# A change to a kernel

A Trainium2 kernel in raw Bass. Each change is traced through the code before it is run; then its result is given, and at the end why.

## The inputs

From the reference program:

~~~python
kernel_name = 'mk_lm_tower_d2_tok_ids256_r4_82a087'
~~~

The reference program's inputs, by name, type and shape:

~~~text
x: int32 [16, 128]
L0_tok_W: float32 [50257, 64]
L0_attn_Wq: float32 [64, 64]
L0_attn_Wk: float32 [64, 64]
L0_attn_Wv: float32 [64, 64]
L0_ffn_gamma: float32 [64]
L0_ffn_beta: float32 [64]
L0_ffn_Wr: float32 [64, 8]
L0_ffn_br: float32 [8]
L0_ffn_W1: float32 [8, 64, 128]
L0_ffn_b1: float32 [8, 128]
L0_ffn_W2: float32 [8, 128, 64]
L0_ffn_b2: float32 [8, 64]
L1_attn_Wq: float32 [64, 64]
L1_attn_bq: float32 [64]
L1_attn_Wk: float32 [64, 64]
L1_attn_bk: float32 [64]
L1_attn_Wv: float32 [64, 64]
L1_attn_bv: float32 [64]
L1_attn_Wg: float32 [64, 192]
L1_attn_bg: float32 [192]
L1_attn_input_bias: float32 [64]
L1_attn_norm_scale: float32 [64]
L1_ffn_route_id: int32 [64]
L1_ffn_Wi: float32 [128, 64]
L1_ffn_bi: float32 [128]
L1_ffn_Wr: float32 [2, 16, 128, 128]
L1_ffn_br: float32 [2, 16, 128]
L1_ffn_Ws: float32 [2, 1, 128, 128]
L1_ffn_bs: float32 [2, 1, 128]
L1_ffn_Wo: float32 [64, 128]
L1_ffn_bo: float32 [64]
~~~

## The kernel

This version passes the check below. Parts that the changes do not touch are left out, as marked.

~~~python
from contextlib import ExitStack
import numpy as np
import concourse.bass as bass
from concourse import mybir
P = 128
B = 16
D = 64
HALVES = 2
Q = 4
BQ = B // Q
PQ = BQ // HALVES
C = BQ * D
E = 8
HID = 128
NE1 = 16
L1 = 2
GROUPS = 64
GT = B * P // GROUPS
GQ = GROUPS // Q
STEP = 4
PARTS = 3
LEVELS = 7
EPS = 1e-5
SCALE = D ** -0.5
MASKED = 1e10
ALU = mybir.AluOpType
ACT = mybir.ActivationFunctionType
# ... lines 28 to 30 left out
AX = mybir.AxisListType
C_ID = 0
C_CAUSAL = C_ID + P
C_TIE = C_CAUSAL + P
C_RANK = C_TIE + E * E
C_POS = C_RANK + E
C_HALF = C_POS + D
C_POW = C_HALF + HALVES
C_ROW = C_POW + BQ
C_SUM = C_ROW + 1
C_MASK = C_SUM + LEVELS * P
N_CONST = C_MASK + (LEVELS + 1) * P
U_BANKS = (2, 3, 4, 7)
(M_V0, M_F, M_I, M_Q, M_K, M_V, M_O) = range(7)
NM = 7
(K_GAMMA, K_BETA, K_BGI, K_IB, K_BGF, K_BQ, K_BK) = range(7)
NK = 7
R_BR = 0
R_NS = R_BR + E
R_BO = R_NS + D
R_BV = R_BO + D
R_BG = R_BV + D
NR = R_BG + D
W_WO = 0
W_B1 = W_WO + D
W_BI = W_B1 + E
NW = W_BI + 1
# ... lines 58 to 85 left out
def shape_constants_bf16():
    c = np.zeros((P, E + 1, P), np.float32)
    for e in range(E):
        for p in range(PARTS):
            c[p * E + e, e, :] = 1
    c[:, E, :] = np.eye(P)
    return c.reshape(P, (E + 1) * P).astype(mybir.dt.np(BF16))
def tower(nc, table, tokens, route, consts_d, pick_d, wqk_d, diag_d, wr_d, first_d, cols_d, rows_d, w2_d, hid_d, b2_d,
          routed_d, shared_d, bias_d, shared_bias_d, out):
    with ExitStack() as ctx:
        def sb(name, shape, dt=F32):
            return ctx.enter_context(nc.sbuf_tensor(name, shape, dt))
        def sem(name):
            return ctx.enter_context(nc.semaphore(name))
        psum = ctx.enter_context(nc.psum_tensor("psum", [P, 8, 512], F32))
# ... lines 101 to 104 left out
        GN = 4
# ... lines 106 to 112 left out
        def carve(n):
            taken[0] += n
            return early[:, taken[0] - n:taken[0]]
# ... lines 116 to 122 left out
        cols = sb("cols", [P, NK])
# ... lines 124 to 147 left out
        xT = norm[:, 1, :]
# ... lines 149 to 183 left out
        G = work[:, 0:4, :].rearrange("p (a n) (m c) -> p a (n m) c", a=2, c=C)
# ... lines 185 to 203 left out
        route_in = sem("route_in")
        slots_in = sem("slots_in")
        embed_in = [sem(f"embed_in{q}") for q in range(Q)]
        out_done = sem("out_done")
        diag_zeroed = sem("diag_zeroed")
        apart_zeroed = sem("apart_zeroed")
        nm_zeroed = sem("nm_zeroed")
        rows_zeroed = sem("rows_zeroed")
        level_zeroed = sem("level_zeroed")
        score_w_ps = sem("score_w_ps")
        score_w_ok = sem("score_w_ok")
        setup_ok = sem("setup_ok")
        ln_stats = [sem(f"ln_stats{n}") for n in range(4)]
        ln_rstd = [sem(f"ln_rstd{n}") for n in range(4)]
        ln_out = [sem(f"ln_out{n}") for n in range(4)]
        xT_ps = [sem(f"xT_ps{n}") for n in range(4)]
        xT_ok = [sem(f"xT_ok{n}") for n in range(4)]
        z_ps = sem("z_ps")
        z_ok = sem("z_ok")
        pick_in = sem("pick_in")
        bias_in = sem("bias_in")
        hot_ok = sem("hot_ok")
        v_ps = sem("v_ps")
        s_ps = sem("s_ps")
        s_masked = sem("s_masked")
        s_bias = sem("s_bias")
        prob_ok = sem("prob_ok")
        vs_ok = sem("vs_ok")
        av_ps = sem("av_ps")
        av_added = sem("av_added")
        logit_ps = sem("logit_ps")
# ... lines 235 to 238 left out
        wT_ok = sem("wT_ok")
# ... lines 240 to 289 left out
        out_ok = sem("out_ok")
        v_order = sem("v_order")
        g_order = sem("g_order")
        a_order = sem("a_order")
        def qs(q):
            return slice(q * C, (q + 1) * C)
        def G_of(q):
            return G_first if q == 0 else G[:, q % 2, :, :]
        def slots_of(q, g):
            W = L1 * HID
            if q < 2:
                return slots_a, (q * GQ + g) * W
            if q == 2:
                return (gone, g * W) if g < GN else (slots_b, g * W)
            return early, g * W
        def per_seq(ap, n=BQ, k=D):
            return ap.unsqueeze(2).to_broadcast([P, n, k])
        def repeated(ap, n, k):
            return ap.unsqueeze(1).to_broadcast([P, n, k])
        block = ctx.enter_context(nc.Block())
        @block.sync
        def _(sp):
            sp.dma_start(tok_sb[:, :], tokens).then_inc(tok_in, 16)
            sp.dma_start(wqk[:, :, :], wqk_d).then_inc(small_in, 16)
            sp.dma_start(consts[:, 0:C_SUM], consts_d[:, 0:C_SUM]).then_inc(consts_in, 16)
            sp.dma_start(rows[:, :], rows_d.partition_broadcast(P)).then_inc(small_in, 16)
            sp.wait_ge(diag_zeroed, 1)
            for n in range(HALVES):
                part = slice(n * D, (n + 1) * D)
                sp.dma_start(diag[part, :, part], diag_d).then_inc(diag_in, 16)
                sp.dma_start(router_w[part, n * E:(n + 1) * E], wr_d).then_inc(diag_in, 16)
                sp.dma_start(cols[part, :], cols_d).then_inc(diag_in, 16)
                sp.dma_start(first[part, :, :], first_d[:, 0:E]).then_inc(first_in, 16)
                sp.dma_start(wi[part, :], first_d[:, E]).then_inc(first_in, 16)
            sp.dma_start(w2, w2_d).then_inc(hid_in, 16)
            sp.dma_start(hidw[:, :], hid_d).then_inc(hid_in, 16)
            sp.dma_start(pick[:, :, :].rearrange("p e m -> p (e m)"), pick_d).then_inc(pick_in, 16)
            sp.wait_ge(rows_zeroed, 1)
            for n in range(BQ):
                sp.dma_start(b2[n * E:(n + 1) * E, n * D:(n + 1) * D], b2_d).then_inc(pick_in, 16)
            sp.dma_start(route_sb[:, :], route.partition_broadcast(P)).then_inc(route_in, 16)
            sp.dma_start(shared[:, :], shared_d).then_inc(slots_in, 16)
            sp.dma_start(routed[:, :], routed_d).then_inc(slots_in, 16)
            for n in range(PARTS):
                sp.dma_start(bias_rows[32 * n:32 * n + NE1, :], bias_d).then_inc(bias_in, 16)
            sp.dma_start(bias_sh[:, :], shared_bias_d.partition_broadcast(P)).then_inc(bias_in, 16)
            sp.dma_start(consts[:, C_SUM:], consts_d[:, C_SUM:]).then_inc(levels_in, 16)
            for q in range(Q):
                sp.wait_ge(out_ok, q + 1)
                sp.dma_start(out[q * BQ:(q + 1) * BQ].rearrange("b t d -> t b d"),
                             outs[:, qs(q)].rearrange("p (b d) -> p b d", b=BQ)).then_inc(out_done, 16)
            sp.wait_ge(out_done, 16 * Q)
        @block.gpsimd
        def _(gp):
            def power(n, q, scale, shift, src, wait, done):
                seqs = slice(q * BQ, (q + 1) * BQ)
                gp.wait_ge(*wait)
                nc.gpsimd.tensor_scalar(var[:, n, seqs], src, scale, shift, ALU.mult, ALU.add).then_inc(g_order, 1)
                count[0] += 1
                gp.wait_ge(g_order, count[0])
                nc.gpsimd.tensor_tensor(rstd[:, n, seqs], var[:, n, seqs], consts[:, C_POW:C_POW + BQ],
                                        ALU.pow).then_inc(done, 1)
# ... lines 352 to 365 left out
            def gather(q):
                for b in range(q * BQ, (q + 1) * BQ):
                    nc.gpsimd.indirect_dma_start(
                        out=h[:, b * D:(b + 1) * D], out_offset=None, in_=table,
                        in_offset=bass.IndirectOffsetOnAxis(ap=tok_sb[:, b:b + 1], axis=0),
                    ).then_inc(embed_in[q], 16)
# ... lines 372 to 396 left out
            W = L1 * HID
# ... lines 398 to 420 left out
            def mask_levels(q):
                gp.wait_ge(score_ok, q + 1)
                if q >= 2:
                    gp.wait_ge(u_ps, 4 * (q - 1))
                for n in range(3, LEVELS + 1):
                    mask = consts[:, C_MASK + n * P:C_MASK + (n + 1) * P]
                    last = nc.gpsimd.tensor_tensor(
                        level_s[:, q % 2, n, :].rearrange("p (b t) -> p b t", b=BQ),
                        score[:, q % 2, :].rearrange("p (b t) -> p b t", b=BQ),
                        repeated(mask, BQ, P), ALU.mult)
                last.then_inc(level_s_ok, 1)
            def out_factor(q):
                seqs = slice(q * BQ, (q + 1) * BQ)
                gp.wait_ge(rden_ok, 1)
                gp.wait_ge(ms_ok, q + 1)
                nc.gpsimd.tensor_tensor(var[:, 3, seqs], var[:, 3, seqs], rden2[:, seqs], ALU.mult).then_inc(g_order, 1)
                count[0] += 1
                power(4, q, 1.0 / D, 1e-8, var[:, 3, seqs], (g_order, count[0]), g_order)
                count[0] += 1
                gp.wait_ge(g_order, count[0])
                nc.gpsimd.tensor_tensor(factor[:, seqs], rstd[:, 4, seqs], rden[:, seqs], ALU.mult).then_inc(rms_ok, 1)
            for q in range(Q):
                gp.wait_ge(gates_read, q + 1)
                nc.gpsimd.tensor_scalar(li[:, qs(q)], li[:, qs(q)], -10.0, None, ALU.mult).then_inc(log_i_ok, 1)
            for q in range(Q):
                gp.wait_ge(scan_ok, q + 1)
                li3 = li[:, qs(q)].rearrange("p (b t) -> p b t", b=PQ)
                nc.gpsimd.tensor_tensor(li3, nm[:, q * PQ:(q + 1) * PQ, 1:P + 1], li3,
                                        ALU.subtract).then_inc(in_log_ok, 1)
# ... lines 450 to 458 left out
            out_factor(1)
            norm_power(3, 0)
            merge(2, GN, 4)
            out_factor(2)
            norm_power(3, 1)
            merge(2, GN + 4, 4)
            out_factor(3)
            norm_power(3, 2)
            norm_power(3, 3)
            merge(2, GN + 8, GQ - GN - 8)
            merge(3, 0, 8)
        @block.scalar
        def _(act):
            def copy_xT(n, q):
                act.wait_ge(xT_ps[n], q + 1)
                src = psum[:, q % 2, 0:C]
                if n == 3:
                    copy_apart(src, q, lambda o, i, part: nc.scalar.activation(o, i, ACT.Copy), xT_ok[3])
                elif n == 1:
                    def affine(o, i, part):
                        return nc.scalar.activation(o, i, ACT.Identity, bias=cols[part, K_BETA:K_BETA + 1],
                                                    scale=cols[part, K_GAMMA:K_GAMMA + 1])
                    affine(xT[:, qs(q)], src, slice(0, P))
                    copy_apart(src, q, affine, xT_ok[1])
                else:
                    nc.scalar.activation(xT[:, qs(q)], src, ACT.Copy).then_inc(xT_ok[n], 1)
            def copy_apart(src, q, copy, done):
                for n in range(HALVES):
                    part = slice(n * D, (n + 1) * D)
                    last = copy(apart[part, q, n, :], src[part], part)
                last.then_inc(done, 1)
            def copy_z(q):
                act.wait_ge(z_ps, q + 1)
                copy_apart(psum[:, 2, 0:C], q, lambda o, i, part: nc.scalar.activation(o, i, ACT.Copy), z_ok)
            def softmax_exp(q):
                act.wait_ge(s_bias, q + 1)
                if q >= 2:
                    act.wait_ge(av_ps, q - 1)
                for j in range(BQ):
                    k = q * BQ + j
                    last = nc.scalar.activation(prob[:, q % 2, j, :], sc[:, q % 2, j, :], ACT.Exp,
                                                bias=nbias[:, k:k + 1], scale=SCALE,
                                                accum_out=psums[:, k:k + 1])
                last.then_inc(prob_ok, 1)
            def normalise(n, q):
                act.wait_ge(ln_rstd[n], q + 1)
                for b in range(q * BQ, (q + 1) * BQ):
                    last = nc.scalar.activation(xn[:, b * D:(b + 1) * D], h[:, b * D:(b + 1) * D], ACT.Identity,
                                                bias=shift1[:, b:b + 1], scale=rstd[:, n, b:b + 1])
                last.then_inc(ln_out[n], 1)
            act.wait_ge(nm_zeroed, 1)
            nc.scalar.activation(nbias[:, 0:1], nm[:, 0, 0:1], ACT.Exp).then_inc(a_order, 1)
            act.wait_ge(diag_in, 16 * 6)
            act.wait_ge(apart_zeroed, 1)
            copy_xT(0, 0)
            copy_z(0)
            copy_xT(0, 1)
            copy_z(1)
            softmax_exp(0)
            copy_xT(0, 2)
            copy_z(2)
            softmax_exp(1)
            copy_xT(0, 3)
            normalise(1, 0)
            copy_z(3)
            softmax_exp(2)
            normalise(1, 1)
            copy_xT(1, 0)
            softmax_exp(3)
            def router_tanh(q):
                act.wait_ge(logit_off, q + 1)
                nc.scalar.activation(off[:, q % 2, :, :], off[:, q % 2, :, :], ACT.Tanh).then_inc(tanh_ok, 1)
            def copy_wT(q):
                act.wait_ge(wT_ps, q + 1)
                if q >= 2:
                    act.wait_ge(spread_ps, E * (q - 1))
                    act.wait_ge(y_ps, q - 1)
                nc.scalar.activation(wT_b[0:PARTS * E, q % 2, :], turned_w[0:PARTS * E, 0:512], ACT.Copy)
                nc.scalar.activation(wT_f[0:BQ * E, q % 2, :], psum[0:BQ * E, 1, C:C + P], ACT.Copy).then_inc(wT_ok, 1)
            def gelu(k):
                act.wait_ge(up_ps, k + 1)
                if k >= 4:
                    act.wait_ge(down_ps, k - 3)
                nc.scalar.activation(hid[:, k % 4, :], psum[:, 3 + k % 2, :], ACT.Gelu,
                                     bias=hidw[:, W_B1 + k % E:W_B1 + k % E + 1]).then_inc(up_ok, 1)
            def copy_yT(q):
                act.wait_ge(down_ps, E * (q + 1))
                if q >= 2:
                    act.wait_ge(y_ps, q - 1)
                nc.scalar.activation(yT[:, q % 2, :], psum[:, 7, 0:C], ACT.Copy).then_inc(yT_ok, 1)
            act.wait_ge(hid_in, 32)
            act.wait_ge(rows_zeroed, 1)
            gelu(0)
            gelu(1)
            router_tanh(0)
            copy_wT(0)
            copy_xT(1, 1)
            for k in range(2, Q * E):
                q, e = k // E, k % E
                gelu(k)
                if e == 4 and q + 2 < Q:
                    normalise(1, q + 2)
                if e == 1:
                    copy_wT(q)
                    if q + 1 < Q:
                        copy_xT(1, q + 1)
                if e == 3 and q >= 1:
                    copy_yT(q - 1)
                if e == 7 and q + 1 < Q:
                    router_tanh(q + 1)
            copy_yT(Q - 1)
            act.wait_ge(setup_ok, 1)
            def gates(q):
                act.wait_ge(gates_ps, q + 1)
                nc.scalar.activation(li[:, qs(q)], psum[:, 2 + q % 2 * 3, 0:C], ACT.Tanh, bias=cols2[:, 0:1],
                                     scale=0.1)
                nc.scalar.activation(sp[:, qs(q)], psum[:, 2 + q % 2 * 3, C:2 * C], ACT.Relu,
                                     bias=cols[:, K_BGF:K_BGF + 1])
                nc.scalar.activation(fs[:, qs(q)], psum[:, 2 + q % 2 * 3, C:2 * C], ACT.Abs,
                                     bias=cols[:, K_BGF:K_BGF + 1]).then_inc(a_order, 1)
                nc.scalar.activation(kT[:, qs(q)], psum[:, 3 + q % 2 * 3, 0:C], ACT.Identity, bias=cols2[:, 2:3],
                                     scale=SCALE).then_inc(gates_read, 1)
                act.wait_ge(a_order, q + 2)
                nc.scalar.activation(fs[:, qs(q)], fs[:, qs(q)], ACT.Tanh, scale=0.5).then_inc(tanh_f_ok, 1)
            def copy_score(q):
                act.wait_ge(score_ps, q + 1)
                if q == 0:
                    act.wait_ge(level_zeroed, 1)
                if q >= 2:
                    act.wait_ge(level_s_ok, q - 1)
                    act.wait_ge(u_ps, 4 * (q - 1))
                src = psum[:, 5 + q % 2, :].rearrange("p (b t) -> p b t", b=BQ)
                dst = level_s[:, q % 2, :, :].rearrange("p n (b t) -> p n b t", b=BQ)
                for n in range(3):
                    half = P >> (n + 1)
                    for s in range(0, P, 2 * half):
                        at = slice(s + half, s + 2 * half)
                        nc.scalar.activation(dst[s:s + half, n, :, at], src[s:s + half, :, at], ACT.Copy)
                nc.scalar.activation(score[:, q % 2, :], psum[:, 5 + q % 2, :], ACT.Copy).then_inc(score_ok, 1)
# ... lines 598 to 604 left out
            for q in range(Q):
                nc.scalar.activation(fs[:, qs(q)], fs[:, qs(q)], ACT.Ln, bias=half[:, 0:1],
                                     scale=0.5).then_inc(ln_f_ok, 1)
            act.wait_ge(vo_ok, Q)
            nc.scalar.activation(vo[:, :, P:2 * P], vo[:, :, P:2 * P], ACT.Sigmoid).then_inc(sig_ok, 1)
            def decays(q):
                act.wait_ge(expo_ok, q + 1)
                act.wait_ge(in_log_ok, q + 1)
                nc.scalar.activation(fs[:, qs(q)], phi[:, qs(q)], ACT.Exp)
                nc.scalar.activation(li[:, qs(q)], li[:, qs(q)], ACT.Exp).then_inc(decay_ok, 1)
            def copy_decays(q):
                act.wait_ge(decay_ps, q + 1)
                if q >= 2:
                    act.wait_ge(vi_ok, q - 1)
                nc.scalar.activation(phi_t[:, q, :], psum[:, 4, 0:C], ACT.Copy)
                nc.scalar.activation(iota_t[:, q % 2, :], psum[:, 4, C:2 * C], ACT.Copy).then_inc(decay_t, 1)
# ... lines 621 to 633 left out
            def squares(q):
                act.wait_ge(gated_ok, q + 1)
                for b in range(BQ):
                    last = nc.scalar.activation(sq[:, b * D:(b + 1) * D], gated[:, q % 2, b * D:(b + 1) * D],
                                                ACT.Square, accum_out=var[:, 3, q * BQ + b:q * BQ + b + 1])
                last.then_inc(ms_ok, 1)
# ... lines 640 to 662 left out
            def relu_first(q):
                act.wait_ge(f0_ps, q + 1)
                if q == 0:
                    act.wait_ge(u_read, 4 * (Q - 1))
                if q >= 2:
                    act.wait_ge(layer_ps[0], q - 1)
                nc.scalar.activation(f0[:, q % 2, :], psum[:, 2, :], ACT.Relu,
                                     bias=hidw[:, W_BI:W_BI + 1]).then_inc(f0_ok, 1)
            def copy_turned(n, q):
                act.wait_ge(turned_ps[n], q + 1)
                if q == 0 and n == 0:
                    act.wait_ge(u_read, 4 * Q)
                if q >= 2 and n == 0:
                    act.wait_ge(layer_ps[1], q - 1)
                if q >= 2 and n == 1:
                    act.wait_ge(fo_ps, q - 1)
                nc.scalar.activation((f1, f2)[n][:, q % 2, :], psum[:, 5 + n, :], ACT.Copy).then_inc(turned_ok[n], 1)
            relu_first(0)
            squares(Q - 1)
            copy_xT(3, 1)
            for i in range(Q + 1):
                if i + 1 < Q:
                    relu_first(i + 1)
                if i < Q:
                    copy_turned(0, i)
                if 0 <= i - 1 < Q:
                    copy_turned(1, i - 1)
                if i + 2 < Q:
                    copy_xT(3, i + 2)
        @block.tensor
        def _(pe):
            def transpose_x(n, q):
                pe.wait_ge(ln_out[n], q + 1)
                if q >= 2:
                    pe.wait_ge(xT_ok[n], q - 1)
                elif n >= 1:
                    pe.wait_ge(xT_ok[n - 1], Q - 1 + q)
                for b in range(PQ):
                    last = nc.tensor.transpose(psum[:, q % 2, b * P:(b + 1) * P],
                                               xn[:, q * C + b * P:q * C + (b + 1) * P], ident)
                last.then_inc(xT_ps[n], 1)
            pe.wait_ge(consts_in, 16)
            pe.wait_ge(small_in, 32)
            for n in range(HALVES):
                last = nc.tensor.matmul(psum[n * D:(n + 1) * D, 7, 0:D], wqk[:, 0, :], wqk[:, 1, :],
                                        start=True, stop=True)
            last.then_inc(score_w_ps, 1)
            def project(q):
                pe.wait_ge(xT_ok[0], q + 1)
                if q >= 1:
                    pe.wait_ge(z_ok, q)
                nc.tensor.matmul(psum[:, 2, 0:C], score_w[:, :], xT[:, qs(q)], start=True, stop=True).then_inc(z_ps, 1)
            def scores(q):
                pe.wait_ge(z_ok, q + 1)
                if q >= 2:
                    pe.wait_ge(s_masked, q - 1)
                for b in range(PQ):
                    last = nc.tensor.matmul(psum[:, 5 + q % 2, b * 2 * P:(b + 1) * 2 * P],
                                            xT[:, q * C + b * P:q * C + (b + 1) * P],
                                            apart[:, q, :, b * P:(b + 1) * P], start=True, stop=True)
                last.then_inc(s_ps, 1)
                if q >= 2:
                    pe.wait_ge(vs_ok, q - 1)
                for b in range(PQ):
                    last = nc.tensor.matmul(psum[:, 3 + q % 2, b * P:(b + 1) * P],
                                            xT[:, q * C + b * P:q * C + (b + 1) * P], diag[:, M_V0, :],
                                            start=True, stop=True)
                last.then_inc(v_ps, 1)
            def attend(q):
                pe.wait_ge(prob_ok, q + 1)
                pe.wait_ge(vs_ok, q + 1)
                if q >= 1:
                    pe.wait_ge(av_added, q)
                for b in range(PQ):
                    for n in range(HALVES):
                        at = slice(b * P + n * D, b * P + (n + 1) * D)
                        last = nc.tensor.matmul(psum[:, 7, at], prob[:, q % 2, b * HALVES + n, :],
                                                vs[:, q % 2, at], start=True, stop=True)
                last.then_inc(av_ps, 1)
# ... lines 742 to 749 left out
            def router(q):
                pe.wait_ge(xT_ok[1], q + 1)
                if q == 0:
                    pe.wait_ge(xT_ok[0], Q)
                else:
                    pe.wait_ge(wT_ok, q)
                for b in range(PQ):
                    last = nc.tensor.matmul(psum[:, 1, b * HALVES * E:(b + 1) * HALVES * E],
                                            xT[:, q * C + b * P:q * C + (b + 1) * P], router_w[:, :],
                                            start=True, stop=True)
                last.then_inc(logit_ps, 1)
            def turn_weights(q):
                pe.wait_ge(weights_ok, q + 1)
                for b in range(PQ):
                    for n in range(HALVES):
                        at = (n * PQ + b) * P
                        nc.tensor.transpose(turned_w[0:PARTS * E, at:at + P],
                                            wsplit[:, q % 2, b * HALVES + n, :, :].rearrange("p a e -> p (a e)"),
                                            ident_b)
                nc.tensor.transpose(psum[0:BQ * E, 1, C:C + P],
                                    wfull[:, q % 2, :, :].rearrange("p b e -> p (b e)"), ident).then_inc(wT_ps, 1)
            def up(k):
                if k < 2:
                    pe.wait_ge(first_in, 64)
                    pe.wait_ge(vs_ok, Q - 1 + k)
                if k % E == 0:
                    pe.wait_ge(xT_ok[1], k // E + 1)
                if k >= 2:
                    pe.wait_ge(up_ok, k - 1)
                nc.tensor.matmul(psum[:, 3 + k % 2, :], first[:, k % E, :],
                                 apart[:, k // E, :, :].rearrange("p h c -> p (h c)"),
                                 start=True, stop=True).then_inc(up_ps, 1)
            def spread(k):
                if k == 0:
                    pe.wait_ge(s_masked, Q)
                if k % E == 0:
                    pe.wait_ge(wT_ok, k // E + 1)
                if k >= 2:
                    pe.wait_ge(weigh_ok, k - 1)
                nc.tensor.matmul(psum[:, 5 + k % 2, :], pick[:, k % E, :], wT_b[:, k // E % 2, :],
                                 start=True, stop=True).then_inc(spread_ps, 1)
            def down(k):
                pe.wait_ge(weigh_ok, k + 1)
                if k == 0:
                    pe.wait_ge(av_added, Q)
                    pe.wait_ge(hid_in, 32)
                elif k % E == 0:
                    pe.wait_ge(yT_ok, k // E)
                e = k % E
                for n in range(HALVES):
                    last = nc.tensor.matmul(psum[n * D:(n + 1) * D, 7, 0:C],
                                            w2[:, e * D:(e + 1) * D],
                                            hid[:, k % 4, n * C:(n + 1) * C], start=e == 0, stop=e == E - 1)
                last.then_inc(down_ps, 1)
            def experts_out(q):
                pe.wait_ge(yT_ok, q + 1)
                if q >= 1:
                    pe.wait_ge(y_added, q)
                nc.tensor.matmul(psum[:, 2, 0:C], wT_f[:, q % 2, :], b2[:, :], start=True, stop=False,
                                 skip_group_check=True)
                for b in range(PQ):
                    last = nc.tensor.matmul(psum[:, 2, b * P:(b + 1) * P], yT[:, q % 2, b * P:(b + 1) * P], ident,
                                            start=False, stop=b == PQ - 1, skip_group_check=True)
                last.then_inc(y_ps, 1)
# ... lines 814 to 817 left out
            attend(Q - 1)
            up(1)
            pe.wait_ge(pick_in, 16 * (1 + BQ))
            turn_weights(0)
            pe.wait_ge(z_ok, Q)
            for k in range(Q * E + 2):
                q, e = k // E, k % E
                if k + 2 < Q * E:
                    up(k + 2)
                if k < Q * E:
                    spread(k)
                if k >= 2:
                    down(k - 2)
                if e == 0 and q + 1 < Q:
                    transpose_x(1, q + 1)
                if e == 2 and q + 1 < Q:
                    router(q + 1)
                if e == 3 and q >= 1:
                    experts_out(q - 1)
                if e == 7 and q + 1 < Q:
                    turn_weights(q + 1)
            experts_out(Q - 1)
            def gates(q):
                pe.wait_ge(xT_ok[2], q + 1)
                if q == 0:
                    pe.wait_ge(y_added, Q)
                    pe.wait_ge(up_ok, Q * E)
                    pe.wait_ge(weigh_ok, Q * E)
                    pe.wait_ge(yT_ok, Q)
                if q >= 2:
                    pe.wait_ge(gates_read, q - 1)
                for k, (bank, at) in zip((M_I, M_F, M_K), ((2, 0), (2, C), (3, 0))):
                    nc.tensor.matmul(psum[:, bank + q % 2 * 3, at:at + C], diag[:, k, :], xT[:, qs(q)],
                                     start=True, stop=True)
                if q >= 1:
                    pe.wait_ge(q_ok, q)
                last = nc.tensor.matmul(psum[:, 4, 0:C], diag[:, M_Q, :], xT[:, qs(q)], start=True, stop=True)
                last.then_inc(gates_ps, 1)
                if q >= 1:
                    pe.wait_ge(vo_ok, q)
                for b in range(PQ):
                    last = nc.tensor.matmul(psum[:, 7, b * 2 * P:(b + 1) * 2 * P],
                                            xT[:, q * C + b * P:q * C + (b + 1) * P],
                                            diag[:, M_V:M_O + 1, :].rearrange("p m c -> p (m c)"),
                                            start=True, stop=True)
                last.then_inc(vo_ps, 1)
            def score(q):
                pe.wait_ge(gates_read, q + 1)
                pe.wait_ge(q_ok, q + 1)
                if q < 2:
                    pe.wait_ge(gates_read, Q)
                else:
                    pe.wait_ge(score_ok, q - 1)
                for b in range(PQ):
                    last = nc.tensor.matmul(psum[:, 5 + q % 2, b * 2 * P:(b + 1) * 2 * P],
                                            kT[:, q * C + b * P:q * C + (b + 1) * P],
                                            apart[:, q, :, b * P:(b + 1) * P], start=True, stop=True)
                last.then_inc(score_ps, 1)
            def decays(q):
                pe.wait_ge(decay_ok, q + 1)
                if q == 0:
                    pe.wait_ge(q_ok, Q)
                else:
                    pe.wait_ge(decay_t, q)
                for k, src in enumerate((phi, li)):
                    for b in range(PQ):
                        last = nc.tensor.transpose(psum[:, 4, k * C + b * P:k * C + (b + 1) * P],
                                                   src[:, q * C + b * P:q * C + (b + 1) * P], ident)
                last.then_inc(decay_ps, 1)
            def normaliser(q):
                pe.wait_ge(nq_ok, q + 1)
                if q == 0:
                    pe.wait_ge(vo_ok, Q)
                for b in range(PQ):
                    k = q * BQ + b * HALVES
                    last = nc.tensor.matmul(psum[:, 7, k:k + HALVES],
                                            sp[:, q * C + b * P:q * C + (b + 1) * P],
                                            consts[:, C_HALF:C_HALF + HALVES], start=True, stop=True)
                last.then_inc(den_ps, 1)
# ... lines 897 to 903 left out
            def arguments(q, n):
                k = 3 * q + n
                if q == 0 and n == 0:
                    pe.wait_ge(levels_in, 16)
                    pe.wait_ge(xT_ok[2], Q)
                pe.wait_ge(decay_t, q + 1)
                if k >= 2:
# ... lines 911 to 958 left out
            def feed_first(q):
                pe.wait_ge(xT_ok[3], q + 1)
                if q == 0:
                    pe.wait_ge(u_read, 4 * Q - 3)
                else:
                    pe.wait_ge(f0_ok, q)
                nc.tensor.matmul(psum[:, 2, :], wi[:, :], apart[:, q, :, :].rearrange("p h c -> p (h c)"),
                                 start=True, stop=True).then_inc(f0_ps, 1)
# ... lines 967 to 990 left out
            def turn(n, q):
                pe.wait_ge(token_ok[n], q + 1)
                if q == 0 and n == 0:
                    pe.wait_ge(score_ok, Q)
                if q >= 1:
                    pe.wait_ge(turned_ok[n], q)
                for t in range(BQ):
                    last = nc.tensor.transpose(psum[:, 5 + n, t * P:(t + 1) * P],
                                               token[:, n, t * P:(t + 1) * P], ident)
                last.then_inc(turned_ps[n], 1)
# ... lines 1001 to 1031 left out
        def _(dve):
            count = [0]
            def link(ins):
                count[0] += 1
                ins.then_inc(v_order, 1)
                dve.wait_ge(v_order, count[0])
# ... lines 1038 to 1047 left out
            def gate_biases():
                dve.wait_ge(small_in, 32)
                dve.wait_ge(diag_in, 16 * 6)
                for n in range(2):
                    for s in range(HALVES):
                        nc.vector.tensor_copy(gate_bias[:, (n * HALVES + s) * D:(n * HALVES + s + 1) * D],
                                              rows[:, R_BV + n * D:R_BV + (n + 1) * D])
                link(nc.vector.tensor_tensor(cols2[:, 0:1], cols[:, K_BGI:K_BGI + 1], cols[:, K_IB:K_IB + 1], ALU.add))
                link(nc.vector.tensor_scalar(cols2[:, 0:1], cols2[:, 0:1], 0.1, None, ALU.mult))
                nc.vector.tensor_scalar(cols2[:, 2:3], cols[:, K_BK:K_BK + 1], SCALE, None, ALU.mult).then_inc(setup_ok, 1)
            def feed_one_hot():
                dve.wait_ge(route_in, 16)
                link(nc.vector.tensor_copy(route_f[:, :], route_sb[:, :]))
                nc.vector.tensor_scalar(one_hot[:, :].rearrange("p (g t) -> p g t", g=GROUPS),
                                        per_seq(route_f[:, :], GROUPS, GT), consts[:, C_ROW:C_ROW + 1], None,
                                        ALU.is_equal).then_inc(hot_ok, 1)
            def feed_biases():
                dve.wait_ge(bias_in, 16 * (PARTS + 1))
                link(nc.vector.tensor_tensor(bias_rows[:, :], bias_rows[:, :], bias_sh[:, :], ALU.add))
                for n, spans in enumerate((((0, P),), ((32, 64), (64, P)), ((64, P),))):
                    for lo, hi in spans:
                        if n > 0:
                            link(nc.vector.tensor_tensor(bias_rows[lo:hi, :], bias_rows[lo:hi, :],
                                                         bias_b[lo:hi, :], ALU.subtract))
                        link(nc.vector.tensor_copy(bias_b[lo:hi, :], bias_rows[lo:hi, :]))
                nc.vector.memset(route_f[:, 0:1], 0.0).then_inc(hot_ok, 1)
            def stats(n, q):
                for b in range(q * BQ, (q + 1) * BQ):
                    last = nc.vector.bn_stats(bn[:, b, :], h[:, b * D:(b + 1) * D])
                link(last)
                for b in range(q * BQ, (q + 1) * BQ):
                    last = nc.vector.bn_aggr(mv[:, n, b, :], bn[:, b, :])
                last.then_inc(ln_stats[n], 1)
            def normalise(n, q):
                dve.wait_ge(ln_rstd[n], q + 1)
                for b in range(q * BQ, (q + 1) * BQ):
                    last = nc.vector.tensor_scalar(xn[:, b * D:(b + 1) * D], h[:, b * D:(b + 1) * D],
                                                   mv[:, n, b, 0:1], rstd[:, n, b:b + 1], ALU.subtract, ALU.mult)
                last.then_inc(ln_out[n], 1)
            def embed(q):
                dve.wait_ge(embed_in[q], 16 * BQ)
                link(nc.vector.tensor_tensor(h[:, qs(q)].rearrange("p (b d) -> p b d", b=BQ),
                                             h[:, qs(q)].rearrange("p (b d) -> p b d", b=BQ),
                                             repeated(consts[:, C_POS:C_POS + D], BQ, D), ALU.add))
                stats(0, q)
            def softmax_bias(q):
                dve.wait_ge(s_ps, q + 1)
                if q >= 2:
                    dve.wait_ge(prob_ok, q - 1)
                nc.vector.tensor_tensor(sc[:, q % 2, :, :],
                                        psum[:, 5 + q % 2, :].rearrange("p (b t) -> p b t", b=BQ),
                                        repeated(consts[:, C_CAUSAL:C_CAUSAL + P], BQ, P),
                                        ALU.subtract).then_inc(s_masked, 1)
                dve.wait_ge(s_masked, q + 1)
                seqs = slice(q * BQ, (q + 1) * BQ)
                link(nc.vector.tensor_reduce(nmax[:, seqs], sc[:, q % 2, :, :], AX.X, ALU.max, negate=True))
                nc.vector.tensor_scalar(nbias[:, seqs], nmax[:, seqs], SCALE, None, ALU.mult).then_inc(s_bias, 1)
            def scale_v(q):
                seqs = slice(q * BQ, (q + 1) * BQ)
                dve.wait_ge(prob_ok, q + 1)
                link(nc.vector.reciprocal(rsum[:, seqs], psums[:, seqs]))
                dve.wait_ge(v_ps, q + 1)
                if q >= 2:
                    dve.wait_ge(av_ps, q - 1)
                nc.vector.tensor_tensor(vs[:, q % 2, :].rearrange("p (b d) -> p b d", b=BQ),
                                        psum[:, 3 + q % 2, 0:C].rearrange("p (b d) -> p b d", b=BQ),
                                        per_seq(rsum[:, seqs]), ALU.mult).then_inc(vs_ok, 1)
            def add_attention(q):
                dve.wait_ge(av_ps, q + 1)
                nc.vector.tensor_tensor(h[:, qs(q)], psum[:, 7, 0:C], h[:, qs(q)], ALU.add).then_inc(av_added, 1)
                dve.wait_ge(av_added, q + 1)
                stats(1, q)
            dve.wait_ge(consts_in, 16)
            def compare(q):
                a = q % 2
                lg, cmp = logit[:, a], ge[:, a]
                dve.wait_ge(logit_ps, q + 1)
                link(nc.vector.tensor_tensor(lg, psum[:, 1, 0:BQ * E].rearrange("p (b e) -> p b e", b=BQ),
                                             repeated(rows[:, R_BR:R_BR + E], BQ, E), ALU.add))
                link(nc.vector.tensor_tensor(cmp, lg.unsqueeze(2).to_broadcast([P, BQ, E, E]),
                                             lg.unsqueeze(3).to_broadcast([P, BQ, E, E]), ALU.is_ge))
                flat = cmp.rearrange("p b e j -> p b (e j)")
                link(nc.vector.tensor_tensor(flat, flat, repeated(consts[:, C_TIE:C_TIE + E * E], BQ, E * E),
                                             ALU.mult))
            def rank(q):
                a = q % 2
                cmp, se, bk = ge[:, a], sel[:, a], back[:, a]
                nc.vector.tensor_reduce(se, cmp, AX.X, ALU.add)
                link(nc.vector.tensor_reduce(bk, cmp.rearrange("p b e j -> p b j e"), AX.X, ALU.add))
                link(nc.vector.tensor_tensor(se, se, bk, ALU.subtract))
                link(nc.vector.tensor_tensor(se, se, repeated(consts[:, C_RANK:C_RANK + E], BQ, E), ALU.is_lt))
            def centre(q):
                a = q % 2
                lg, se, bk = logit[:, a], sel[:, a], back[:, a]
                link(nc.vector.tensor_tensor(bk, se, lg, ALU.mult))
                link(nc.vector.tensor_reduce(lsum[:, a, :], bk, AX.X, ALU.add))
                link(nc.vector.tensor_scalar(lsum[:, a, :], lsum[:, a, :], 0.5, None, ALU.mult))
                nc.vector.tensor_tensor(off[:, a], lg, per_seq(lsum[:, a, :], BQ, E), ALU.subtract).then_inc(logit_off, 1)
            def weights(q):
                a = q % 2
                dve.wait_ge(tanh_ok, q + 1)
                if q >= 2:
                    dve.wait_ge(wT_ps, q - 1)
                link(nc.vector.tensor_scalar(off[:, a], off[:, a], 0.5, 0.5, ALU.mult, ALU.add))
                link(nc.vector.tensor_tensor(wfull[:, a], off[:, a], sel[:, a], ALU.mult))
                link(nc.vector.tensor_copy(wsplit[:, a, :, 0, :], wfull[:, a]))
                link(nc.vector.tensor_tensor(wrest[:, a], wfull[:, a], wsplit[:, a, :, 0, :], ALU.subtract))
                link(nc.vector.tensor_copy(wsplit[:, a, :, 1, :], wrest[:, a]))
                link(nc.vector.tensor_tensor(wrest[:, a], wrest[:, a], wsplit[:, a, :, 1, :], ALU.subtract))
                nc.vector.tensor_copy(wsplit[:, a, :, 2, :], wrest[:, a]).then_inc(weights_ok, 1)
            def weigh(k):
                dve.wait_ge(up_ok, k + 1)
                dve.wait_ge(spread_ps, k + 1)
                nc.vector.tensor_tensor(hid[:, k % 4, :], psum[:, 5 + k % 2, :], hid[:, k % 4, :],
                                        ALU.mult).then_inc(weigh_ok, 1)
            def add_experts(q):
                dve.wait_ge(y_ps, q + 1)
                nc.vector.tensor_tensor(h[:, qs(q)], psum[:, 2, 0:C], h[:, qs(q)], ALU.add).then_inc(y_added, 1)
                dve.wait_ge(y_added, q + 1)
                stats(2, q)
# ... lines 1168 to 1180 left out
            normalise(0, 3)
            softmax_bias(2)
            add_attention(1)
            scale_v(2)
            softmax_bias(3)
            add_attention(2)
            scale_v(3)
            compare(0)
            rank(0)
            add_attention(3)
            centre(0)
            weights(0)
            for k in range(Q * E):
                q, e = k // E, k % E
                weigh(k)
                if e == 2 and q + 1 < Q:
                    compare(q + 1)
                if e == 3 and q + 1 < Q:
                    rank(q + 1)
                if e == 4 and q + 1 < Q:
                    centre(q + 1)
                if e == 6 and q + 1 < Q:
                    weights(q + 1)
                if k == 5:
                    feed_one_hot()
                if k == 7:
                    feed_biases()
                if e == 5 and q >= 1:
                    add_experts(q - 1)
                if e == 7 and q >= 1:
                    normalise(2, q - 1)
            add_experts(Q - 1)
            normalise(2, Q - 1)
            def add_vo_bias(q):
                dve.wait_ge(vo_ps, q + 1)
                nc.vector.tensor_tensor(vo[:, q * PQ:(q + 1) * PQ, :],
                                        psum[:, 7, :].rearrange("p (b c) -> p b c", b=PQ),
                                        repeated(gate_bias[:, :], PQ, 2 * HALVES * D), ALU.add).then_inc(vo_ok, 1)
            def stabiliser(q):
                dve.wait_ge(ln_f_ok, q + 1)
                link(nc.vector.tensor_tensor(sp[:, qs(q)], sp[:, qs(q)], fs[:, qs(q)], ALU.subtract))
                dve.wait_ge(log_i_ok, q + 1)
                for b in range(q * PQ, (q + 1) * PQ):
                    at = slice(b * P, (b + 1) * P)
                    last = nc.vector.tensor_tensor_scan(nm[:, b, 1:P + 1], sp[:, at], li[:, at], 0.0, ALU.add, ALU.min)
                last.then_inc(scan_ok, 1)
                dve.wait_ge(scan_ok, q + 1)
                pairs = slice(q * PQ, (q + 1) * PQ)
                def two(tile):
                    return tile[:, qs(q)].rearrange("p (b t) -> p b t", b=PQ)
                link(nc.vector.tensor_tensor(two(phi), nm[:, pairs, 1:P + 1], nm[:, pairs, 0:P], ALU.subtract))
                nc.vector.tensor_tensor(two(phi), two(phi), two(sp), ALU.subtract).then_inc(expo_ok, 1)
            def normaliser(q):
                dve.wait_ge(decay_ok, q + 1)
                link(nc.vector.tensor_tensor(sp[:, qs(q)], li[:, qs(q)], kT[:, qs(q)], ALU.mult))
                for b in range(q * PQ, (q + 1) * PQ):
                    at = slice(b * P, (b + 1) * P)
                    last = nc.vector.tensor_tensor_scan(sp[:, at], fs[:, at], sp[:, at], 0.0, ALU.mult, ALU.add)
                link(last)
                nc.vector.tensor_tensor(sp[:, qs(q)], sp[:, qs(q)], qT[:, qs(q)], ALU.mult).then_inc(nq_ok, 1)
            def weigh_v(q):
                dve.wait_ge(decay_t, q + 1)
                nc.vector.tensor_tensor(vo[:, q * PQ:(q + 1) * PQ, 0:P],
                                        vo[:, q * PQ:(q + 1) * PQ, 0:P],
                                        iota_t[:, q % 2, :].rearrange("p (b c) -> p b c", b=PQ),
                                        ALU.mult).then_inc(vi_ok, 1)
            def add_q_bias(q):
                dve.wait_ge(gates_ps, q + 1)
                bias = cols[:, K_BQ:K_BQ + 1]
                nc.vector.tensor_scalar(qT[:, qs(q)], psum[:, 4, 0:C], bias, None, ALU.add)
                for n in range(HALVES):
                    part = slice(n * D, (n + 1) * D)
                    last = nc.vector.tensor_scalar(apart[part, q, n, :], psum[part, 4, 0:C], bias[part], None,
                                                   ALU.add)
                last.then_inc(q_ok, 1)
# ... lines 1256 to 1258 left out
            def level_v(q, n):
                k = 3 * q + n
                dve.wait_ge(G_ok, 4 * q + n + 1)
                dve.wait_ge(vi_ok, q + 1)
                if k >= 4:
                    before = k - 4
                    dve.wait_ge(u_ps, 4 * (before // 3) + before % 3 + 1)
                nc.vector.tensor_tensor(
                    vg[:, k % 4, :, :].rearrange("p n (b c) -> p n b c", b=PQ),
                    G_of(q)[:, 2 * n:2 * n + 2, :].rearrange("p n (b c) -> p n b c", b=PQ),
                    vo[:, q * PQ:(q + 1) * PQ, 0:P].unsqueeze(1).to_broadcast([P, 2, PQ, P]),
                    ALU.mult).then_inc(vg_ok, 1)
            def level_u(q, n):
                k = 4 * q + n
                dve.wait_ge(u_ps, k + 1)
                dve.wait_ge(G_ok, k + 1)
                nc.vector.tensor_tensor(ug[:, 2 * n:2 * n + 2, :].rearrange("p n c -> p (n c)"),
                                        psum[:, U_BANKS[n], :],
                                        G_of(q)[:, 2 * n:2 * n + 2, :].rearrange("p n c -> p (n c)"),
                                        ALU.mult).then_inc(u_read, 1)
            def gate_out(q):
                dve.wait_ge(u_read, 4 * q + 4)
                link(nc.vector.tensor_reduce(acc[:, :], ug[:, :, :].rearrange("p n c -> p c n"), AX.X, ALU.add))
                nc.vector.tensor_tensor(gated[:, q % 2, :].rearrange("p (b c) -> p b c", b=PQ),
                                        acc[:, :].rearrange("p (b c) -> p b c", b=PQ),
                                        vo[:, q * PQ:(q + 1) * PQ, P:2 * P], ALU.mult).then_inc(gated_ok, 1)
            def add_recurrence(q):
                dve.wait_ge(rms_ok, q + 1)
                for b in range(BQ):
                    g = gated[:, q % 2, b * D:(b + 1) * D]
                    last = nc.vector.scalar_tensor_tensor(g, g, factor[:, q * BQ + b:q * BQ + b + 1],
                                                          rows[:, R_NS:R_NS + D], ALU.mult, ALU.mult)
                link(last)
                link(nc.vector.tensor_tensor(h[:, qs(q)], h[:, qs(q)], gated[:, q % 2, :], ALU.add))
                stats(3, q)
            def relu_tokens(n, q):
                dve.wait_ge(layer_ps[n], q + 1)
                if q >= 1:
                    dve.wait_ge(turned_ps[n], q)
                nc.vector.tensor_scalar(token[:, n, :], psum[:, 3 + n, :], 0.0, None, ALU.max).then_inc(token_ok[n], 1)
# ... lines 1299 to 1338 left out
            def add_last_bias(q):
                dve.wait_ge(ln_out[3], q + 1)
                h3 = h[:, qs(q)].rearrange("p (b d) -> p b d", b=BQ)
                nc.vector.tensor_tensor(h3, h3, repeated(rows[:, R_BO:R_BO + D], BQ, D), ALU.add).then_inc(biased, 1)
            for i in range(Q + 2):
# ... lines 1344 to 1351 left out
                if 0 <= i - 2 < Q:
                    q = i - 2
                    dve.wait_ge(fo_ps, q + 1)
                    dve.wait_ge(biased, q + 1)
                    nc.vector.tensor_tensor(outs[:, qs(q)], psum[:, 7, 0:C], h[:, qs(q)], ALU.add).then_inc(out_ok, 1)
def kernel(**inputs):
    import concourse.bacc as bacc
# ... lines 1359 to 1386 left out
    for name, x in arrays.items():
        x = np.ascontiguousarray(x)
        feeds[f"in_{name}"] = x
        args.append(nc.dram_tensor(f"in_{name}", x.shape, mybir.dt.from_np(x.dtype), kind="ExternalInput").ap())
    out = nc.dram_tensor("out_0", (B, P, D), F32, kind="ExternalOutput").ap()
# ... lines 1392 to 1395 left out
~~~

## The check

Each version is built for the chip and then run in the instruction-level simulator with its race detector on. The run must end, and the outputs must be finite and agree with the reference within bounds. A version can fail by a data race, a semaphore race, a deadlock, NaN or inf, wrong values, a read of memory that it has not written, or a refusal by the build. The simulator fills memory that was never written with NaN and refuses most reads of bytes that still belong to an earlier tile. The race detector takes semaphore waits and drains, with what follows from them, as order. Queue order serves between TensorE's matmuls and transposes, except in the row-tile case below; on another engine it does not order a compute instruction's write after an earlier compute instruction's read, whatever the distance. It also counts as data races, when nothing orders them, two engines on one PSUM bank and 32-partition quadrant, reads included; two matmuls from different row tiles of one tiling mode into one bank and quadrant; and two Pool instructions in which different Q7 cores both read or both write the same 16 partitions, the cores being counted from each operand's start partition. A wait on an engine's compute instruction covers its earlier compute instructions. Most reads of SBUF or PSUM bytes last written under another tensor's name are refused, padding included.

## Change 1, to the kernel above

~~~diff
--- before.py
+++ after.py
@@ -216,6 +216,7 @@
         ln_stats = [sem(f"ln_stats{n}") for n in range(4)]
         ln_rstd = [sem(f"ln_rstd{n}") for n in range(4)]
         ln_out = [sem(f"ln_out{n}") for n in range(4)]
+        x_apart_ok = sem("x_apart_ok")
         xT_ps = [sem(f"xT_ps{n}") for n in range(4)]
         xT_ok = [sem(f"xT_ok{n}") for n in range(4)]
         z_ps = sem("z_ps")
@@ -302,6 +303,8 @@
             if q == 2:
                 return (gone, g * W) if g < GN else (slots_b, g * W)
             return early, g * W
+        def bank_of(n, q):
+            return 0 if n == 1 else q % 2
         def per_seq(ap, n=BQ, k=D):
             return ap.unsqueeze(2).to_broadcast([P, n, k])
         def repeated(ap, n, k):
@@ -471,17 +474,18 @@
         def _(act):
             def copy_xT(n, q):
                 act.wait_ge(xT_ps[n], q + 1)
-                src = psum[:, q % 2, 0:C]
+                src = psum[:, bank_of(n, q), 0:C]
                 if n == 3:
                     copy_apart(src, q, lambda o, i, part: nc.scalar.activation(o, i, ACT.Copy), xT_ok[3])
                 elif n == 1:
-                    def affine(o, i, part):
-                        return nc.scalar.activation(o, i, ACT.Identity, bias=cols[part, K_BETA:K_BETA + 1],
-                                                    scale=cols[part, K_GAMMA:K_GAMMA + 1])
-                    affine(xT[:, qs(q)], src, slice(0, P))
-                    copy_apart(src, q, affine, xT_ok[1])
+                    affine(xT[:, qs(q)], src, slice(0, P)).then_inc(xT_ok[1], 1)
                 else:
                     nc.scalar.activation(xT[:, qs(q)], src, ACT.Copy).then_inc(xT_ok[n], 1)
+            def affine(o, i, part):
+                return nc.scalar.activation(o, i, ACT.Identity, bias=cols[part, K_BETA:K_BETA + 1],
+                                            scale=cols[part, K_GAMMA:K_GAMMA + 1])
+            def copy_x_apart(q):
+                copy_apart(psum[:, bank_of(1, q), 0:C], q, affine, x_apart_ok)
             def copy_apart(src, q, copy, done):
                 for n in range(HALVES):
                     part = slice(n * D, (n + 1) * D)
@@ -524,6 +528,7 @@
             softmax_exp(2)
             normalise(1, 1)
             copy_xT(1, 0)
+            copy_x_apart(0)
             softmax_exp(3)
             def router_tanh(q):
                 act.wait_ge(logit_off, q + 1)
@@ -556,6 +561,8 @@
             for k in range(2, Q * E):
                 q, e = k // E, k % E
                 gelu(k)
+                if e == 2 and q + 1 < Q:
+                    copy_x_apart(q + 1)
                 if e == 4 and q + 2 < Q:
                     normalise(1, q + 2)
                 if e == 1:
@@ -564,7 +571,7 @@
                         copy_xT(1, q + 1)
                 if e == 3 and q >= 1:
                     copy_yT(q - 1)
-                if e == 7 and q + 1 < Q:
+                if e == 6 and q + 1 < Q:
                     router_tanh(q + 1)
             copy_yT(Q - 1)
             act.wait_ge(setup_ok, 1)
@@ -693,12 +700,16 @@
         def _(pe):
             def transpose_x(n, q):
                 pe.wait_ge(ln_out[n], q + 1)
-                if q >= 2:
+                if n == 1 and q >= 1:
+                    pe.wait_ge(x_apart_ok, q)
+                elif q >= 2:
                     pe.wait_ge(xT_ok[n], q - 1)
+                elif n == 2:
+                    pe.wait_ge(x_apart_ok, Q)
                 elif n >= 1:
                     pe.wait_ge(xT_ok[n - 1], Q - 1 + q)
                 for b in range(PQ):
-                    last = nc.tensor.transpose(psum[:, q % 2, b * P:(b + 1) * P],
+                    last = nc.tensor.transpose(psum[:, bank_of(n, q), b * P:(b + 1) * P],
                                                xn[:, q * C + b * P:q * C + (b + 1) * P], ident)
                 last.then_inc(xT_ps[n], 1)
             pe.wait_ge(consts_in, 16)
@@ -773,7 +784,7 @@
                     pe.wait_ge(first_in, 64)
                     pe.wait_ge(vs_ok, Q - 1 + k)
                 if k % E == 0:
-                    pe.wait_ge(xT_ok[1], k // E + 1)
+                    pe.wait_ge(x_apart_ok, k // E + 1)
                 if k >= 2:
                     pe.wait_ge(up_ok, k - 1)
                 nc.tensor.matmul(psum[:, 3 + k % 2, :], first[:, k % E, :],
@@ -830,7 +841,7 @@
                     down(k - 2)
                 if e == 0 and q + 1 < Q:
                     transpose_x(1, q + 1)
-                if e == 2 and q + 1 < Q:
+                if e == 1 and q + 1 < Q:
                     router(q + 1)
                 if e == 3 and q >= 1:
                     experts_out(q - 1)
@@ -1193,19 +1204,19 @@
             for k in range(Q * E):
                 q, e = k // E, k % E
                 weigh(k)
+                if e == 1 and q + 1 < Q:
+                    compare(q + 1)
                 if e == 2 and q + 1 < Q:
-                    compare(q + 1)
+                    rank(q + 1)
                 if e == 3 and q + 1 < Q:
-                    rank(q + 1)
-                if e == 4 and q + 1 < Q:
                     centre(q + 1)
-                if e == 6 and q + 1 < Q:
+                if e == 5 and q + 1 < Q:
                     weights(q + 1)
-                if k == 5:
+                if k == 4:
                     feed_one_hot()
-                if k == 7:
+                if k == 6:
                     feed_biases()
-                if e == 5 and q >= 1:
+                if e == 4 and q >= 1:
                     add_experts(q - 1)
                 if e == 7 and q >= 1:
                     normalise(2, q - 1)
~~~

### Trace

1. The diff, hunk by hunk.
 - New semaphore `x_apart_ok`.
 - New `bank_of(n, q)`: bank 0 for n == 1, otherwise q % 2.
 - `copy_xT` for n == 1 now writes only `xT` and increments `xT_ok[1]`. `copy_x_apart(q)` writes `apart[:, q]` from the same bank and increments `x_apart_ok`.
 - Calls: `copy_x_apart(0)` after `copy_xT(1, 0)`, then `copy_x_apart(q + 1)` at e == 2. `router_tanh` moves from e 7 to e 6.
 - `transpose_x`: new waits, and the bank from `bank_of`.
 - `up`: waits on `x_apart_ok` at k % E == 0.
 - `router(q + 1)` moves from e 2 to e 1 on PE.
 - DVE: compare, rank, centre, weights, the two feeds and `add_experts` each come one trip earlier.

2. Semaphore counts. `copy_x_apart` runs for 0 before the loop, then at k = 2, 10, 18 for 1, 2, 3, so four increments, all from ACT in order. The waits are `up` at k = 0, 8, 16, 24 (1 to 4), `transpose_x(1, q)` (q = 1 to 3) and `transpose_x(2, 0)` and `(2, 1)` (Q = 4). Every value is reached, and each wait is at-least on one monotone counter.

3. Does any printed reader of `apart` still lean on `xT_ok[1]`? `up` was the one and now waits `x_apart_ok`. `router` reads only `xT` and `router_w`, for which `xT_ok[1]` after the first affine is enough. `copy_apart` passes `cols[part]`, `src[part]` and `apart[part, ...]` on the same partitions. `affine` is bound before any call runs.

4. Bank 0 overwritten too soon? `transpose_x(1, 0)` takes the branch `pe.wait_ge(xT_ok[n - 1], Q - 1 + q)` = `xT_ok[0]` ≥ 3, so `copy_xT(0, 2)` has finished with bank 0; `copy_xT(0, 3)` reads bank 1. `transpose_x(1, 1)` at k = 0 waits `x_apart_ok` ≥ 1, after both reads of quarter 0. `(1, 2)` at k = 8 waits ≥ 2 (ACT k = 2), and `(1, 3)` at k = 16 waits ≥ 3 (ACT k = 10). `(2, 0)` waits 4. ACT issue order is backed here by the check's rule that a wait on an instruction covers its engine's earlier ones.

5. Where does `turned_w` live? Its definition is left out. Suppose it shares bank 0. The Trainium skill's PSUM page makes PE writing and ACT reading one bank and quadrant together a collision, even at disjoint columns. Two meetings need checking.
 - `turn_weights(q + 1)` against `copy_x_apart(q + 1)`: it waits `weights_ok` q + 2. `weights` waits `tanh_ok` q + 2, and `router_tanh(q + 1)` is issued at ACT e == 6, behind `copy_x_apart(q + 1)` at e == 2. For quarter 0, `router_tanh(0)` also follows `copy_x_apart(0)`.
 - `transpose_x(1, q + 1)` at PE k = 8q against `copy_wT(q)`: `spread(8q)` sits just ahead with `pe.wait_ge(wT_ok, k // E + 1)`, which holds PE until `copy_wT(q)` is done.

 If it shares bank 2 instead, `turn_weights(q + 1)` must follow the DVE read in `add_experts(q - 1)`. That read is at e == 4, ahead of `weights(q + 1)` at e == 5, so the same `weights_ok` orders it. Either placement is safe.

6. Bank 1 with the earlier router. `router(q + 1)` writes columns 0:32 after `wT_ok` ≥ q + 1, so `copy_wT(q)` has left bank 1, and the chain wT_ps, weights_ok puts `compare(q)` before it. The n == 1 transposes no longer go there, so no ACT read of bank 1 competes. `compare(q + 1)` then reads; the next PE write, `turn_weights(q + 1)`, waits for `weights_ok`. `transpose_x(2, 1)` into bank 1 comes after `spread(24)` on PE, which waited `wT_ok` 4.

7. Deadlock around k = 8q + 1? PE blocks in `router(q + 1)` for `copy_xT(1, q + 1)`, which ACT issues after `gelu(8q+1)` and `copy_wT(q)`. Middle trip q = 1: `gelu(9)` needs `up(9)` (PE k = 7) and `down_ps` ≥ 6, i.e. `down(5)` (PE k = 7). `copy_wT(1)` needs `turn_weights(1)` (PE k = 7). `copy_xT(1, 2)` needs `transpose_x(1, 2)` (PE k = 8), which needs `normalise(1, 2)` at ACT k = 4. All are earlier in PE order. DVE `weigh(9)` needs `spread(9)`, issued before the router in the same trip. For q = 0, `copy_xT(1, 1)` precedes `gelu(2)` on ACT and needs `transpose_x(1, 1)` from PE k = 0, ahead of `router(1)` at k = 1. No cycle.

8. Does DVE e == 5 wait on itself? `weights(q + 1)` needs `router_tanh(q + 1)`, after `gelu(8q+6)`. With q = 0: `gelu(6)` needs `up(6)` (first in PE k = 4, waiting `up_ok` 5, gelu(4)) and `down_ps` ≥ 3, i.e. `down(2)` (PE k = 4), needing `weigh(2)`. `spread(4)` before it needs `weigh_ok` 3. DVE has already issued weigh(0..5), so these are met. The tanh's `logit_off` comes from `centre` at e == 3. With q = 2, `gelu(22)` needs `down(18)` and `weigh(18)`, likewise past.

9. `add_experts(q - 1)` at e == 4: it needs `experts_out(q - 1)` at PE k = 8q + 3, which needs `copy_yT(q - 1)` after `gelu(8q+3)`. For q = 1, `gelu(11)` needs `down(7)` (PE k = 9, weigh(7)) and `copy_yT(0)` needs `down_ps` 8, the same instruction. `weigh(12)` ahead on DVE uses `spread(12)`, issued after `experts_out(0)`. It closes. The DVE add touches `h` of quarter q − 1, while ACT `normalise(1, q + 2)` reads quarter q + 2.

10. DVE same-engine hazards in the moved blocks. `compare` ends in `link`, so `rank` may read `ge`; `rank` ends linked before `centre`. Buffers of parity a were last used by `weights(q - 1)`, behind its own links and later ones. `feed_biases` at k = 6 rewrites `route_f[:, 0:1]`, read by the unlinked compare in `feed_one_hot` at k = 4; the links inside `feed_biases` (and `weights(1)` at k = 5) wait on later DVE instructions and so cover that read. `wsplit` reuse keeps `wT_ps` ≥ q − 1.

11. Do `one_hot` or `route_f` alias memory still in use at k = 4? Their allocation is left out. The extra ordering lost is `gelu(5)`, `spread(5)` and what precedes them. The printed instructions in that gap, such as `normalise(1, 2)` writing `xn`, give no sign of shared bytes, but the allocation cannot be confirmed.

12. Reuse of `xT` and `apart`: affine writes keep their place or come later than before. PE's n = 0 reads precede the `xT_ps[1]` increment the copies wait on. The left-out PE calls before the loop see `xT_ok[1]` and `x_apart_ok` for quarter 0 both before `softmax_exp(3)`, so no new blocking order arises there.

13. Weighing: no printed line shows a fault. The riskiest new access is the delayed read of bank 0 by `copy_x_apart(q + 1)`. It is closed by `pe.wait_ge(x_apart_ok, q)` and, for `turn_weights`, by the tanh chain. The residual doubt is the unseen placement of `one_hot`. The forecast is a pass.

Verdict before the run: it passes the check (chance of passing: 88 in 100).

### Result

The version passed the check.

## Why change 1 passed

A near version failed with a data race:

~~~text
PsumBankConflict: PSUM bank conflict (core 0): PE WRITE(psum) and the earlier Activation READ(psum) both use PSUM bank 1, partitions 0-31, and nothing orders them: the earlier instruction is Activation instruction #48 and engine PE is only synchronized with Activation instructions through #46.
Prior Instruction I-1234 : ACT Activation out=[dt.float32@apart_set+512:[[2048, 64], [1, 256]]] in=[dt.float32@psum_set+512:[[4096, 64], [1, 256]], dt.float32@cols_set+1:[[7, 64], [1, 1]], dt.float32@cols_set:[[7, 64], [1, 1]], 0] func=ActivationFunctionType.Identity 
[cut]
~~~

From that version to this one:

~~~diff
--- before.py
+++ after.py
@@ -304,4 +304,6 @@
                 return (gone, g * W) if g < GN else (slots_b, g * W)
             return early, g * W
+        def bank_of(n, q):
+            return 0 if n == 1 else q % 2
         def per_seq(ap, n=BQ, k=D):
             return ap.unsqueeze(2).to_broadcast([P, n, k])
@@ -473,5 +475,5 @@
             def copy_xT(n, q):
                 act.wait_ge(xT_ps[n], q + 1)
-                src = psum[:, q % 2, 0:C]
+                src = psum[:, bank_of(n, q), 0:C]
                 if n == 3:
                     copy_apart(src, q, lambda o, i, part: nc.scalar.activation(o, i, ACT.Copy), xT_ok[3])
@@ -484,5 +486,5 @@
                                             scale=cols[part, K_GAMMA:K_GAMMA + 1])
             def copy_x_apart(q):
-                copy_apart(psum[:, q % 2, 0:C], q, affine, x_apart_ok)
+                copy_apart(psum[:, bank_of(1, q), 0:C], q, affine, x_apart_ok)
             def copy_apart(src, q, copy, done):
                 for n in range(HALVES):
@@ -699,10 +701,14 @@
             def transpose_x(n, q):
                 pe.wait_ge(ln_out[n], q + 1)
-                if q >= 2:
-                    pe.wait_ge(x_apart_ok if n == 1 else xT_ok[n], q - 1)
+                if n == 1 and q >= 1:
+                    pe.wait_ge(x_apart_ok, q)
+                elif q >= 2:
+                    pe.wait_ge(xT_ok[n], q - 1)
+                elif n == 2:
+                    pe.wait_ge(x_apart_ok, Q)
                 elif n >= 1:
-                    pe.wait_ge(x_apart_ok if n == 2 else xT_ok[n - 1], Q - 1 + q)
+                    pe.wait_ge(xT_ok[n - 1], Q - 1 + q)
                 for b in range(PQ):
-                    last = nc.tensor.transpose(psum[:, q % 2, b * P:(b + 1) * P],
+                    last = nc.tensor.transpose(psum[:, bank_of(n, q), b * P:(b + 1) * P],
                                                xn[:, q * C + b * P:q * C + (b + 1) * P], ident)
                 last.then_inc(xT_ps[n], 1)
~~~

The split lets PE run ahead of the second read of the transposed block. `xT_ok[1]` now rises after the first affine alone, and `router(q + 1)` writes PSUM bank 1 on that count, while `copy_x_apart(q + 1)` is still to read the block for `apart`.

The near version kept the n == 1 block in bank `q % 2`, so quarters 1 and 3 lay in columns 0:256 of bank 1, where `router` writes the logits over columns 0:32. Its message shows that pair of engines: an unordered PE write of bank 1 and an Activation Identity read into `apart_set` with `cols_set` scale and bias, which is `copy_x_apart`. The PE writer is not named, but the printed Activation calls, counted from one, make #46 `copy_xT(1, 1)`, whose count `router(1)` waits on, and #48 the first half of `copy_x_apart(1)`. `router(1)` is the only PE write of bank 1 between that wait and the next PE wait on a later Activation instruction, in `up(4)`. In the kernel before the change, `xT_ok[1]` was incremented only by the last `copy_apart` write, which covered both reads.

`return 0 if n == 1 else q % 2` moves the block out of bank 1. Sharing bank 0 across quarters is then closed by `pe.wait_ge(x_apart_ok, q)`, and the n == 2 transposes by `pe.wait_ge(x_apart_ok, Q)`.

The rule, from the check and the message, is one PSUM bank and 32-partition quadrant for two unordered engines, reads included. The Trainium skill's PSUM page gives the same rule as a hardware error.

The trace in hindsight. The forecast was right. Step 6 decided it: "the n == 1 transposes no longer go there, so no ACT read of bank 1 competes". Step 4 closes the reuse of bank 0: `x_apart_ok` 1, 2, 3 for quarters 1 to 3, and 4 for n == 2. Step 3 calls `xT_ok[1]` enough for `router`'s operands; its output bank is the risk, taken up only in step 6.

Step 13 ranks bank 0 as the riskiest access, whereas the near version broke on bank 1.

Steps 5 and 11 rested on left-out allocations of `turned_w` and `one_hot`; the pass settles both for the simulator. Step 12 rested on left-out PE calls before the loop, also settled there.

To carry over. When one semaphore's increment is split so that a consumer may start after the first of two PSUM reads, check every PE write that waits on the earlier count for the bank and quadrant the second read still uses, even at other columns.
